# Low-rank conditioned linear layer, then an FP8-rounded feed-forward with residual

A Trainium2 kernel in raw Bass, and a series of changes to it. Each change is traced through the code, then its result is given.

The kernel normalises `cond`, runs a small MLP on the tensor engine, and multiplies its output by sixteen slices of `w2` to get two low-rank factors for each batch. Slices in `SPLIT` pass through `part_hi[i % 2]` (scalar engine) and `part_lo[i % 2]` (vector engine); slices in `WHOLE` are read straight from `y` with `h_whole`, and `w2_used` counts two increments per slice of either kind. `finish_factors` spreads the sums from banks 4 and 5 over the rows that are then copied into `a_stack` and `b_stack`, and each batch's layer, `base_sb` plus identity plus factor product, multiplies `x` in high and low parts. The result is scaled, rounded to FP8 steps by bit operations, multiplied by `w_q`, and added to `x`, which is reloaded for every batch but the last. Five hand-written engine programs run side by side, and semaphores, with each engine's own program order, order the buffers that share bytes, such as the `early`, `mid` and `late` sets and the parts of `y`.

## The inputs

The reference program's inputs, by name, type and shape:

~~~text
x: float32 [8, 1024, 512]
cond_1024: float32 [8, 512]
L0_cond_base_layer: float32 [512, 512]
L0_cond_w1: float32 [512, 512]
L0_cond_b1: float32 [512]
L0_cond_w2: float32 [512, 8192]
L0_cond_b2: float32 [8192]
L0_cond_ln_g: float32 [512]
L0_cond_ln_b: float32 [512]
L0_ffn_weight: float32 [512, 512]
L0_ffn_bias: float32 [512]
~~~

## The kernel

This version passes the check below.

~~~python
import concourse.bass as bass
from concourse import mybir
from contextlib import ExitStack
B, T, D = 8, 1024, 512
RANK = 8
P = 128
KC = D // P
N = 512
HALVES = T // N
CHUNK = KC * N
SIDES = 2
SLICES = SIDES * RANK
WHOLE = [5, 10]
SPLIT = [n for n in range(SLICES) if n not in WHOLE]
BR = B * RANK
QUAD = 32
PER_STACK = QUAD // RANK
STACKS = B // PER_STACK
LN_EPS = 1e-5
FP8_MAX = 448.0
HALF_STEP = 8.0
KEEP_MASK = -16
TO_SMALLEST_STEP = 1.5 * 2.0 ** (23 - 9)
def adaln_ffn(nc, x, cond, base, w1, b1, w2, b2, ln_g, ln_b, w, bias, out):
    f32, f32r, bf16, i16 = mybir.dt.float32, mybir.dt.float32r, mybir.dt.bfloat16, mybir.dt.int16
    ALU, ACT, AX = mybir.AluOpType, mybir.ActivationFunctionType, mybir.AxisListType
    LAST = B - 1
    ctx = ExitStack()
    with ctx:
        def sb(name, shape, dt, scope=ctx):
            return scope.enter_context(nc.sbuf_tensor(name, shape, dt))
        def sem(name):
            return ctx.enter_context(nc.semaphore(name))
        y = sb("y", [P, B, KC, T], f32)
        w_q = sb("w_q", [P, KC, D], bf16)
        ident = sb("ident", [P, P], f32)
        ones_row = sb("ones_row", [1, P], f32)
        rank_mask = sb("rank_mask", [P, B], f32)
        b1_col = sb("b1_col", [P, KC], f32)
        g_col = sb("g_col", [P, KC], f32)
        lb_col = sb("lb_col", [P, KC], f32)
        bias_col = sb("bias_col", [P, KC], f32)
        tile_max = sb("tile_max", [P, 2 * B * HALVES], f32)
        part_max = sb("part_max", [P, 1], f32)
        w_part_max = sb("w_part_max", [P, 1], f32)
        w_max = sb("w_max", [P, 1], f32)
        all_max = sb("all_max", [1, 1], f32)
        sc = sb("sc", [P, 10], f32)
        w_scale, w_unscale, y_scale, unscale = (sc[:, n:n + 1] for n in (2, 3, 6, 8))
        w1_sb = y[:, LAST, 0:2, :].rearrange("p a (k n) -> p (a k) n", n=D)
        cond_sb = y[0:B, LAST, 2, 0:D]
        early = ExitStack()
        with early:
            h_spread = sb("h_spread", [P, KC, RANK, P], f32r, early)
            b2_sb = sb("b2_sb", [RANK, SIDES, D], f32, early)
            spread_b2 = sb("spread_b2", [RANK, B, RANK], f32, early)
            spread_rows = sb("spread_rows", [P, STACKS, P // QUAD, QUAD], f32, early)
            ae = sb("ae", [B, D], f32, early)
            bands = sb("bands", [P, P // QUAD, STACKS, PER_STACK], f32, early)
            h_whole = sb("h_whole", [P, KC, len(WHOLE), BR], f32, early)
            ln_stats = sb("ln_stats", [B, nc.vector.BN_STATS_DIM], f32, early)
            ln_mv = sb("ln_mv", [B, nc.vector.BN_AGGR_DIM], f32, early)
            ln_s = sb("ln_s", [B, 3], f32, early)
            ae_t = sb("ae_t", [P, KC, B], f32, early)
            h_t = sb("h_t", [P, KC, B], f32, early)
            h_hi = sb("h_hi", [P, KC, B], f32r, early)
        mid = ExitStack()
        with mid:
            layer_hi = sb("layer_hi", [P, KC, D], f32r, mid)
            layer_lo = sb("layer_lo", [P, KC, D], f32r, mid)
            layer_sum = [sb(f"layer_sum{g}", [P, KC, D // 2], f32, mid) for g in range(2)]
            products = layer_sum[0][:, :, :].rearrange("p (s a) n -> p s (a n)", s=SIDES)
            base_sb = sb("base_sb", [P, KC, D], f32, mid)
            a_stack = sb("a_stack", [P, STACKS, D], f32r, mid)
            b_stack = sb("b_stack", [P, STACKS, D], f32r, mid)
            a_own = sb("a_own", [P, D], f32r, mid)
            part_hi, part_lo = zip(*[[sb(f"part_{which}{n}", [P, KC, N], f32r, mid) for which in ("hi", "lo")]
                                     for n in range(2)])
        late = ExitStack()
        with late:
            scaled = sb("scaled", [P, 2, T], f32, late)
            ffn = [scaled[:, j // 2, T // 2 * (j % 2):T // 2 * (j % 2 + 1)].bitcast(bf16) for j in range(KC)]
            pattern = sb("pattern", [P, 2, 2 * T], i16, late)
            resid_a = sb("resid_a", [P, 3, 2, T], f32, late)
            head = sb("head", [P, N], f32, late)
            resid_b = sb("resid_b", [P, 2, 2, T], f32, late)
            y_q = [sb(f"y_q{n}", [P, KC, T], bf16, late) for n in range(2)]
        ps = ctx.enter_context(nc.psum_tensor("ps", [P, 8, N], f32))
        ps_t, ps_h = ps[:, 0, :], ps[:, 1, :]
        PRODUCT_BANK = 4
        FACTOR_BANK = (6, 2)
        ps_bcast, ps_row = ps[:, 4, 0:1], ps[0:1, 4, P:2 * P]
        cond_in = sem("cond_in")
        small_in = sem("small_in")
        w1_in = sem("w1_in")
        b2_in = sem("b2_in")
        base_in = sem("base_in")
        w_in = sem("w_in")
        w2_in = [sem(f"w2_in{n}") for n in range(4)]
        x_in = [sem(f"x_in{n}") for n in range(2)]
        x0_in = sem("x0_in")
        resid_in = [sem(f"resid_in{n}") for n in range(2)]
        consts = sem("consts")
        spread_steps = sem("spread_steps")
        own = sem("own")
        ln_var = sem("ln_var")
        ln_std = sem("ln_std")
        ae_ready = sem("ae_ready")
        ae_moved = sem("ae_moved")
        ae_t_ready = sem("ae_t_ready")
        h_sum = sem("h_sum")
        h_ready = sem("h_ready")
        spread_ready = sem("spread_ready")
        w2_hi = sem("w2_hi")
        w2_lo = sem("w2_lo")
        w2_used = sem("w2_used")
        product_kept = sem("product_kept")
        factor_mm = sem("factor_mm")
        stack_hi = sem("stack_hi")
        stack_lo = sem("stack_lo")
        spread_zero = sem("spread_zero")
        head_kept = sem("head_kept")
        base_ready = sem("base_ready")
        own_ready = sem("own_ready")
        layer_mm = sem("layer_mm")
        layer_summed = sem("layer_summed")
        layer_hi_ready = sem("layer_hi_ready")
        layer_lo_ready = sem("layer_lo_ready")
        x_hi = sem("x_hi")
        x_lo = sem("x_lo")
        y_mm = sem("y_mm")
        y_kept = sem("y_kept")
        y_maxed = sem("y_maxed")
        wait_carrier = sem("wait_carrier")
        w_part_ready = sem("w_part_ready")
        w_max_ready = sem("w_max_ready")
        w_scale_ready = sem("w_scale_ready")
        w_scaled = sem("w_scaled")
        w_steps = sem("w_steps")
        w_q_ready = sem("w_q_ready")
        max_steps = sem("max_steps")
        part_max_ready = sem("part_max_ready")
        max_row = sem("max_row")
        all_max_ready = sem("all_max_ready")
        max_bcast = sem("max_bcast")
        scale_ready = sem("scale_ready")
        unscale_ready = sem("unscale_ready")
        y_scaled = sem("y_scaled")
        q_rounded = sem("q_rounded")
        q_cut = sem("q_cut")
        q_ready = sem("q_ready")
        ffn_mm = sem("ffn_mm")
        ffn_ready = sem("ffn_ready")
        added = sem("added")
        stored = sem("stored")
        def high_half(ap):
            return ap.bitcast(i16).rearrange("p k (n two) -> p k n two", two=2)[:, :, :, 1]
        def w2_slice(n):
            return y[:, n // 2, 2 * (n % 2):2 * (n % 2) + 2, :].rearrange("p a (k n) -> p (a k) n", n=N)
        def w2_half(n, j):
            return w2_slice(n)[:, 2 * j:2 * j + 2, :]
        w_stage = y[:, LAST, 0:2, :]
        w_pattern = y[:, LAST, 2:3, :].rearrange("p a n -> p (a n)").bitcast(i16).rearrange("p (k n) -> p k n", k=2)
        def resid(t, h):
            if isinstance(t, int) and t == 0:
                return y[:, LAST, 2 * h:2 * h + 2, :]
            if isinstance(t, int) and 2 * t + h < 7:
                half = 2 * t + h - 2
                return resid_a[:, half, :, :] if half < 3 else resid_b[:, half - 3, :, :]
            return y[:, t - 3, 0:2, :] if h else y[:, t - 4, 2:4, :]
        A_DONE = 9
        block = ctx.enter_context(nc.Block())
        @block.sync
        def _(sp):
            sp.dma_start(cond_sb, cond).then_inc(cond_in, 16)
            sp.dma_start(w1_sb, w1).then_inc(w1_in, 16)
            for dst, src in ((g_col[:, :], ln_g), (lb_col[:, :], ln_b),
                             (b1_col[:, :], b1), (bias_col[:, :], bias)):
                sp.dma_start(dst, src).then_inc(small_in, 16)
            sp.dma_start(b2_sb[:, :, :], b2).then_inc(b2_in, 16)
            for n in range(4):
                sp.dma_start(w2_slice(n), w2[n]).then_inc(w2_in[n], 16)
            for n in range(4, SLICES):
                sp.wait_ge(w2_in[n % 4], 16 * (n // 4))
                if n == SLICES - 2:
                    sp.wait_ge(spread_ready, 1)
                sp.dma_start(w2_slice(n), w2[n]).then_inc(w2_in[n % 4], 16)
            sp.wait_ge(w2_used, 4)
            sp.dma_start(y[:, 0, :, 0:N], x[0, :, :, 0:N]).then_inc(x_in[0], 16)
            sp.wait_ge(w2_used, 2 * WHOLE[-1] + 2)
            sp.dma_start(base_sb[:, :, :], base).then_inc(base_in, 16)
            sp.dma_start(y[:, 0, :, N:T], x[0, :, :, N:T]).then_inc(x0_in, 16)
            def load_x(b, par, before):
                sp.wait_ge(w2_used, 4 * b + 4)
                if before is not None:
                    sp.wait_ge(x_in[par], before)
                sp.dma_start(y[:, b, :, :], x[b]).then_inc(x_in[par], 16)
            load_x(1, 1, None)
            sp.wait_ge(w2_used, 2 * SLICES)
            sp.dma_start(w_stage, w).then_inc(w_in, 16)
            for b in range(2, B):
                if b == LAST:
                    sp.wait_ge(w_q_ready, 1)
                load_x(b, b % 2, 16 * (b // 2))
            sp.wait_ge(layer_hi_ready, 2 * B)
            sp.wait_ge(layer_lo_ready, 2 * B)
            def load_resid(t, h):
                sp.dma_start(resid(t, h), x[t - 1, :, 2 * h:2 * h + 2, :]).then_inc(resid_in[t % 2], 16)
            load_resid(1, 0)
            load_resid(1, 1)
            load_resid(2, 0)
            sp.wait_ge(y_mm, 4 * LAST + 2)
            load_resid(2, 1)
            sp.wait_ge(resid_in[1], 32)
            load_resid(3, 0)
            for t in range(B):
                if t + 3 < B:
                    sp.wait_ge(q_rounded, KC * (t + 1) + 2)
                    load_resid(t + 3, 1)
                if t + 4 < B:
                    sp.wait_ge(q_rounded, KC * (t + 1) + 4)
                    sp.wait_ge(resid_in[t % 2], 16 * (t + 2 + t % 2))
                    load_resid(t + 4, 0)
                for h in range(2):
                    if t < B - 1:
                        sp.wait_ge(added, 4 * t + 2 * h + 2)
                        sp.dma_start(out[t - 1 if t else LAST, :, 2 * h:2 * h + 2, :], resid(t, h)).then_inc(stored, 16)
            for j in range(KC):
                sp.wait_ge(added, 4 * LAST + j + 1)
                sp.dma_start(out[LAST - 1, :, j, :], resid(LAST, j // 2)[:, j % 2, :]).then_inc(stored, 16)
            sp.wait_ge(stored, 16 * (2 * (B - 1) + KC))
        @block.gpsimd
        def _(pool):
            pool.memset(ident[:, :], 0.0).then_inc(consts, 1)
            pool.memset(ones_row[:, :], 1.0).then_inc(consts, 1)
            pool.memset(bands[:, :, :, :], 1.0).then_inc(consts, 1)
            pool.memset(spread_b2[:, :, :], 0.0).then_inc(spread_steps, 1)
            pool.memset(spread_rows[:, :, :, :], 0.0).then_inc(spread_steps, 1)
            pool.wait_ge(consts, 3)
            pool.affine_select(out=ident[:, :], in_=ident[:, :], compare_op=ALU.not_equal, fill=1.0, base=0,
                               pattern=[[-1, P]], channel_multiplier=1).then_inc(consts, 1)
            pool.memset(h_spread[:, :, :, :].bitcast(f32), 0.0).then_inc(spread_zero, 1)
            pool.memset(h_whole[:, :, :, :], 0.0).then_inc(spread_zero, 1)
            pool.affine_select(out=bands[:, :, :, :], in_=bands[:, :, :, :], compare_op=ALU.is_ge, fill=0.0,
                               base=0, pattern=[[-QUAD, P // QUAD], [0, STACKS], [-RANK, PER_STACK]],
                               channel_multiplier=1).then_inc(consts, 1)
            pool.wait_ge(consts, 5)
            pool.affine_select(out=bands[:, :, :, :], in_=bands[:, :, :, :], compare_op=ALU.is_ge, fill=0.0,
                               base=RANK - 1, pattern=[[QUAD, P // QUAD], [0, STACKS], [RANK, PER_STACK]],
                               channel_multiplier=-1).then_inc(consts, 1)
            pool.wait_ge(spread_steps, 2)
            pool.affine_select(out=spread_b2[:, :, :], in_=spread_b2[:, :, :], compare_op=ALU.not_equal, fill=1.0,
                               base=0, pattern=[[0, B], [-1, RANK]], channel_multiplier=1)\
                .then_inc(spread_steps, 1)
            for part in range(2):
                pool.wait_ge(spread_steps, 3 + part)
                pool.affine_select(out=spread_rows[:, :, :, :], in_=spread_rows[:, :, :, :],
                                   compare_op=ALU.not_equal, fill=1.0, base=-BR * part,
                                   pattern=[[-QUAD, STACKS], [0, P // QUAD], [-1, QUAD]], channel_multiplier=1)\
                    .then_inc(spread_steps, 1)
            pool.wait_ge(w_part_ready, 1)
            pool.partition_all_reduce(w_max[:, :], w_part_max[:, :], P, bass.bass_isa.ReduceOp.max)\
                .then_inc(w_max_ready, 1)
        @block.scalar
        def _(act):
            act.wait_ge(ln_var, 1)
            act.activation(ln_s[:, 1:2], ln_s[:, 0:1], ACT.Sqrt).then_inc(ln_std, 1)
            def split_w2(i):
                n = SPLIT[i]
                act.wait_ge(w2_in[n % 4], 16 * (n // 4 + 1))
                for j in range(2):
                    if i >= 2:
                        act.wait_ge(w2_used, 2 * SPLIT[i - 2] + j + 1)
                    act.activation(part_hi[i % 2][:, 2 * j:2 * j + 2, :], w2_half(n, j), ACT.Copy).then_inc(w2_hi, 1)
            for i in range(2):
                split_w2(i)
            for m in range(KC):
                act.wait_ge(h_sum, KC)
                act.activation(h_t[:, m, :], ps_h[:, B * m:B * (m + 1)], ACT.Gelu,
                               bias=b1_col[:, m:m + 1]).then_inc(h_ready, 1)
            def keep_product(s):
                act.wait_ge(w2_used, 2 * RANK * (s + 1))
                act.activation(products[:, s, :], ps[:, PRODUCT_BANK + s, :], ACT.Copy).then_inc(product_kept, 1)
            def split_x(b, h, par):
                if isinstance(b, int) and b == 0:
                    act.wait_ge(w2_used, 2 * (SLICES - 1 + h))
                else:
                    act.wait_ge(y_mm, 4 * b + 2 * h - 2)
                if isinstance(b, int) and b == 0 and h == 1:
                    act.wait_ge(x0_in, 16)
                else:
                    act.wait_ge(x_in[par], 16 * ((b + 2 - par) // 2) if isinstance(b, int) else 8 * (b - par) + 16)
                act.activation(part_hi[h][:, :, :], y[:, b, :, N * h:N * (h + 1)], ACT.Copy).then_inc(x_hi, 1)
            def keep_y(b, h, g, first_bank, waited=False):
                if not waited:
                    act.wait_ge(y_mm, 4 * b + 2 * h + g + 1)
                    if not isinstance(b, int):
                        act.sem_inc(wait_carrier, 1)
                bank = first_bank + 2 * g
                act.activation(y[:, b, 2 * g:2 * g + 2, N * h:N * (h + 1)], ps[:, bank:bank + 2, :],
                               ACT.Copy).then_inc(y_kept, 1)
            def split_layer(b, g):
                act.wait_ge(layer_summed, 2 * b + g + 1)
                if not (isinstance(b, int) and b == 0):
                    act.wait_ge(y_mm, 4 * b - 1 + g)
                act.activation(layer_hi[:, :, D // 2 * g:D // 2 * (g + 1)], layer_sum[g][:, :, :],
                               ACT.Copy).then_inc(layer_hi_ready, 1)
            def batch(b, par):
                split_x(b, 1, par)
                keep_y(b, 0, 0, 4 * par)
                split_x(b + 1, 0, 1 - par)
                keep_y(b, 0, 1, 4 * par, waited=True)
                for g in range(2):
                    split_layer(b + 1, g)
                    keep_y(b, 1, g, 4 * par, waited=True)
            for i in range(2, A_DONE):
                split_w2(i)
            keep_product(0)
            split_w2(A_DONE)
            act.wait_ge(factor_mm, STACKS)
            act.activation(a_stack[:, :, :], ps[:, FACTOR_BANK[0]:FACTOR_BANK[0] + STACKS, :], ACT.Copy)\
                .then_inc(stack_hi, 1)
            for i in range(A_DONE + 1, len(SPLIT)):
                split_w2(i)
            split_x(0, 0, 0)
            keep_product(1)
            for s in range(STACKS):
                act.wait_ge(factor_mm, STACKS + s + 1)
                act.activation(b_stack[:, s, :], ps[:, FACTOR_BANK[1] + s, :], ACT.Copy).then_inc(stack_hi, 1)
            for g in range(2):
                split_layer(0, g)
            batch(0, 0)
            act.wait_ge(w_scale_ready, 1)
            act.activation(w_stage, w_stage, ACT.Copy, scale=w_scale).then_inc(w_scaled, 1)
            with act.Fori(0, (B - 2) // 2) as i:
                batch(2 * i + 1, 1)
                batch(2 * i + 2, 0)
            split_x(LAST, 1, 1)
            act.wait_ge(y_maxed, 4 * LAST + 1)
            act.activation(head[:, :], ps[:, 4, :], ACT.Copy).then_inc(head_kept, 1)
            def scale_y(t, h):
                act.activation(y[:, t - 1, 2 * h:2 * h + 2, :], y[:, t - 1, 2 * h:2 * h + 2, :], ACT.Copy,
                               scale=y_scale).then_inc(y_scaled, 1)
            def finish_ffn(t, j):
                act.wait_ge(ffn_mm, (1, 3, 3, 4)[j] if isinstance(t, int) and t == 0 else 4 * t + j + 1)
                if not (isinstance(t, int) and t == 0):
                    act.wait_ge(added, 4 * t + j - 3)
                act.activation(ffn[j], ps[:, 2 * j:2 * j + 2, :].rearrange("p a n -> p (a n)"), ACT.Identity,
                               bias=bias_col[:, j:j + 1], scale=unscale).then_inc(ffn_ready, 1)
            def second(t, last=False):
                if isinstance(t, int) and t == 0:
                    for j in range(KC):
                        finish_ffn(t, j)
                    for h in range(2):
                        scale_y(t + 2, h)
                    return
                for h in range(2):
                    finish_ffn(t, 2 * h)
                    finish_ffn(t, 2 * h + 1)
                    if not last:
                        scale_y(t + 2, h)
            act.wait_ge(scale_ready, 1)
            act.wait_ge(head_kept, 1)
            act.wait_ge(y_kept, 4 * LAST)
            for c in range(KC):
                if c >= 2:
                    act.wait_ge(q_rounded, c - 1)
                act.activation(scaled[:, c % 2, 0:N], head[:, :] if c == 0 else ps[:, 4 + c, :], ACT.Copy,
                               scale=y_scale).then_inc(y_scaled, 1)
                act.activation(scaled[:, c % 2, N:T], ps[:, c, :], ACT.Copy, scale=y_scale).then_inc(y_scaled, 1)
            for h in range(2):
                scale_y(1, h)
            act.wait_ge(unscale_ready, 1)
            second(0)
            with act.Fori(1, B - 2) as t:
                second(t)
            second(B - 2, last=True)
            second(LAST, last=True)
        @block.vector
        def _(dve):
            count = [0]
            def then(instruction):
                count[0] += 1
                instruction.then_inc(own, 1)
                dve.wait_ge(own, count[0])
            dve.wait_ge(cond_in, 16)
            then(dve.bn_stats(out=ln_stats[:, :], in_=cond_sb))
            then(dve.bn_aggr(out=ln_mv[:, :], in_=ln_stats[:, :]))
            dve.tensor_scalar(ln_s[:, 0:1], ln_mv[:, 1:2], LN_EPS, None, ALU.add).then_inc(ln_var, 1)
            dve.wait_ge(ln_std, 1)
            then(dve.reciprocal(ln_s[:, 2:3], ln_s[:, 1:2]))
            dve.tensor_scalar(ae[:, :], cond_sb, ln_mv[:, 0:1], ln_s[:, 2:3], ALU.subtract, ALU.mult)\
                .then_inc(ae_ready, 1)
            dve.wait_ge(small_in, 16 * 4)
            for k in range(KC):
                dve.wait_ge(ae_moved, KC)
                dve.tensor_scalar(ae_t[:, k, :], ps_t[:, B * k:B * (k + 1)], g_col[:, k:k + 1], lb_col[:, k:k + 1],
                                  ALU.mult, ALU.add).then_inc(ae_t_ready, 1)
            def split_w2(i, j):
                dve.wait_ge(w2_hi, 2 * i + j + 1)
                dve.tensor_tensor(part_lo[i % 2][:, 2 * j:2 * j + 2, :], w2_half(SPLIT[i], j),
                                  part_hi[i % 2][:, 2 * j:2 * j + 2, :].bitcast(f32), ALU.subtract).then_inc(w2_lo, 1)
            split_w2(0, 0)
            split_w2(0, 1)
            split_w2(1, 0)
            dve.wait_ge(h_ready, KC)
            then(dve.tensor_copy(h_hi[:, :, :], h_t[:, :, :]))
            dve.wait_ge(spread_zero, 2)
            for r in range(RANK):
                dve.tensor_copy(h_spread[:, :, r, r:BR:RANK], h_hi[:, :, :].bitcast(f32))
                last = dve.tensor_tensor(h_spread[:, :, r, BR + r:P:RANK], h_t[:, :, :], h_hi[:, :, :].bitcast(f32),
                                         ALU.subtract)
            for i, n in enumerate(WHOLE):
                last = dve.tensor_copy(h_whole[:, :, i, n % RANK:BR:RANK], h_t[:, :, :])
            last.then_inc(spread_ready, 1)
            dve.wait_ge(consts, 6)
            dve.tensor_reduce(rank_mask[:, :], bands[:, :, :, :].rearrange("p q s n -> p (s n) q"), AX.X, ALU.add)\
                .then_inc(own, 1)
            count[0] += 1
            def stack_low(stack, s, bank, first, rows):
                at = stack[first:first + rows, s, :]
                return dve.tensor_tensor(at, ps[first:first + rows, bank, :], at.bitcast(f32), ALU.subtract)
            def own_rows(b):
                stack = a_stack[:, b // PER_STACK, :] if isinstance(b, int) else \
                    a_stack[:, bass.ds(b // PER_STACK, 1), :].rearrange("p a n -> p (a n)")
                dve.tensor_scalar(a_own[:, :], stack.bitcast(f32), rank_mask[:, b:b + 1] if isinstance(b, int)
                                  else rank_mask[:, bass.ds(b, 1)], None, ALU.mult).then_inc(own_ready, 1)
            def split_x(b, h):
                dve.wait_ge(x_hi, 2 * b + h + 1)
                dve.tensor_tensor(part_lo[h][:, :, :], y[:, b, :, N * h:N * (h + 1)],
                                  part_hi[h][:, :, :].bitcast(f32), ALU.subtract).then_inc(x_lo, 1)
            def sum_layer(b, first_bank):
                for g in range(2):
                    dve.wait_ge(layer_mm, 2 * b + g + 1)
                    if not (isinstance(b, int) and b == 0):
                        dve.wait_ge(layer_hi_ready, 2 * b + g - 1)
                    bank = first_bank + 2 * g
                    dve.tensor_tensor(layer_sum[g][:, :, :], ps[:, bank:bank + 2, :].rearrange("p a (c n) -> p (a c) n", c=2),
                                      base_sb[:, :, D // 2 * g:D // 2 * (g + 1)],
                                      ALU.add).then_inc(layer_summed, 1)
            def split_layer(b, g):
                dve.wait_ge(layer_hi_ready, 2 * b + g + 1)
                dve.tensor_tensor(layer_lo[:, :, D // 2 * g:D // 2 * (g + 1)], layer_sum[g][:, :, :],
                                  layer_hi[:, :, D // 2 * g:D // 2 * (g + 1)].bitcast(f32), ALU.subtract)\
                    .then_inc(layer_lo_ready, 1)
            def max_y(b, h, g):
                if isinstance(b, int) and b == LAST:
                    dve.wait_ge(y_mm, 4 * b + 2 * h + g + 1)
                    bank = 4 * (1 - h) + 2 * g
                    src = ps[:, bank:bank + 2, :]
                else:
                    dve.wait_ge(y_kept, 4 * b + 2 * h + g + 1)
                    src = y[:, b, 2 * g:2 * g + 2, N * h:N * (h + 1)]
                at = 4 * b + 2 * h + g
                dve.tensor_reduce(tile_max[:, at:at + 1] if isinstance(b, int) else tile_max[:, bass.ds(at, 1)],
                                  src, AX.XY, ALU.max,
                                  apply_absolute_value=True).then_inc(y_maxed, 1)
            step = [0]
            def w_then(instruction):
                step[0] += 1
                instruction.then_inc(w_steps, 1)
                dve.wait_ge(w_steps, step[0])
            def weight_scale():
                dve.wait_ge(w_in, 16)
                dve.tensor_reduce(w_part_max[:, :], w_stage, AX.XY, ALU.max, apply_absolute_value=True)\
                    .then_inc(w_part_ready, 1)
                dve.wait_ge(w_max_ready, 1)
                w_then(dve.tensor_scalar(sc[:, 0:1], w_max[:, :], 1e-12, None, ALU.max))
                w_then(dve.reciprocal(sc[:, 1:2], sc[:, 0:1]))
                dve.tensor_scalar(w_scale, sc[:, 1:2], FP8_MAX, FP8_MAX, ALU.mult, ALU.min).then_inc(w_scale_ready, 1)
                dve.wait_ge(w_scale_ready, 1)
                dve.reciprocal(w_unscale, w_scale).then_inc(w_steps, 1)
                step[0] += 1
            def batch(b, par, last=False):
                if not last:
                    own_rows(b + 1)
                split_x(b, 1)
                if isinstance(b, int) and b == 0:
                    weight_scale()
                for g in range(2):
                    max_y(b, 0, g)
                if not last:
                    sum_layer(b + 1, 4 * (1 - par))
                    split_x(b + 1, 0)
                for g in range(2):
                    if not last:
                        split_layer(b + 1, g)
                    max_y(b, 1, g)
            split_w2(1, 1)
            for i in range(2, A_DONE + 1):
                for j in range(2):
                    split_w2(i, j)
            dve.wait_ge(stack_hi, 1)
            for q in (1, 3):
                last = stack_low(a_stack, slice(0, STACKS), slice(FACTOR_BANK[0], FACTOR_BANK[0] + STACKS), QUAD * q, QUAD)
            then(last)
            own_rows(0)
            for i in range(A_DONE + 1, len(SPLIT)):
                for j in range(2):
                    split_w2(i, j)
            dve.wait_ge(base_in, 16)
            for k in range(KC):
                last = dve.tensor_tensor(base_sb[:, k, P * k:P * (k + 1)], base_sb[:, k, P * k:P * (k + 1)],
                                         ident[:, :], ALU.add)
            last.then_inc(base_ready, 1)
            split_x(0, 0)
            for s in range(STACKS):
                dve.wait_ge(stack_hi, 1 + s + 1)
                stack_low(b_stack, s, FACTOR_BANK[1] + s, 2 * QUAD, 2 * QUAD).then_inc(stack_lo, 1)
            dve.wait_ge(base_ready, 1)
            sum_layer(0, 4)
            for g in range(2):
                split_layer(0, g)
            batch(0, 0)
            dve.wait_ge(w_scaled, 1)
            w_then(dve.tensor_scalar(w_pattern, high_half(w_stage), HALF_STEP, None, ALU.add))
            w_then(dve.tensor_scalar(w_pattern, w_pattern, KEEP_MASK, None, ALU.bitwise_and))
            dve.tensor_scalar(w_q[:, :, :].rearrange("p (a k) n -> p a (k n)", a=2), w_pattern.bitcast(bf16),
                              TO_SMALLEST_STEP, TO_SMALLEST_STEP, ALU.add, ALU.subtract).then_inc(w_q_ready, 1)
            with dve.Fori(0, (B - 2) // 2) as i:
                batch(2 * i + 1, 1)
                batch(2 * i + 2, 0)
            batch(LAST, LAST % 2, last=True)
            dve.wait_ge(y_maxed, 4 * B)
            dve.tensor_reduce(part_max[:, :], tile_max[:, :], AX.X, ALU.max).then_inc(part_max_ready, 1)
            dve.wait_ge(max_row, 1)
            dve.tensor_reduce(all_max[:, :], ps_row, AX.X, ALU.max).then_inc(all_max_ready, 1)
            dve.wait_ge(max_bcast, 1)
            dve.tensor_scalar(sc[:, 4:5], ps_bcast, 1e-12, None, ALU.max).then_inc(max_steps, 1)
            dve.wait_ge(max_steps, 1)
            dve.reciprocal(sc[:, 5:6], sc[:, 4:5]).then_inc(max_steps, 1)
            dve.wait_ge(max_steps, 2)
            dve.tensor_scalar(y_scale, sc[:, 5:6], FP8_MAX, FP8_MAX, ALU.mult, ALU.min).then_inc(scale_ready, 1)
            dve.wait_ge(scale_ready, 1)
            dve.reciprocal(sc[:, 7:8], y_scale).then_inc(max_steps, 1)
            dve.wait_ge(max_steps, 3)
            dve.tensor_scalar(unscale, sc[:, 7:8], w_unscale, None, ALU.mult).then_inc(unscale_ready, 1)
            def round_up(t, h):
                dve.wait_ge(q_ready, KC * t - KC + 2 * h + 2)
                dve.wait_ge(y_scaled, 2 * KC + 2 * (t - 1) + h + 1)
                dve.tensor_scalar(pattern[:, h, :].rearrange("p (k n) -> p k n", k=2),
                                  high_half(y[:, t - 1, 2 * h:2 * h + 2, :]), HALF_STEP, None,
                                  ALU.add).then_inc(q_rounded, 2)
            def cut(t, h):
                dve.wait_ge(q_rounded, KC * t + 2 * h + 2)
                dve.tensor_scalar(pattern[:, h, :], pattern[:, h, :], KEEP_MASK, None, ALU.bitwise_and)\
                    .then_inc(q_cut, 2)
            def small_steps(t, h, par):
                dve.wait_ge(q_cut, KC * t + 2 * h + 2)
                if h == 0 and not (isinstance(t, int) and t < 2):
                    dve.wait_ge(ffn_mm, 4 * t - 4)
                dve.tensor_scalar(y_q[par][:, 2 * h:2 * h + 2, :].rearrange("p k n -> p (k n)"),
                                  pattern[:, h, :].bitcast(bf16), TO_SMALLEST_STEP, TO_SMALLEST_STEP,
                                  ALU.add, ALU.subtract).then_inc(q_ready, 2)
            def add_x(t, j, par):
                if j == 0 and not (isinstance(t, int) and t == 0):
                    dve.wait_ge(resid_in[par], 16 * (t + par))
                dve.wait_ge(ffn_ready, 4 * t + j + 1)
                at = resid(t, j // 2)[:, j % 2, :]
                dve.tensor_tensor(at, at, ffn[j], ALU.add).then_inc(added, 1)
            def second(t, par, last=False):
                if not last:
                    for step_of in (round_up, cut):
                        for h in range(2):
                            step_of(t + 1, h)
                    for h in range(2):
                        small_steps(t + 1, h, 1 - par)
                for j in range(KC):
                    add_x(t, j, par)
            def piece(c):
                return pattern[:, c // 2, T * (c % 2):T * (c % 2 + 1)]
            def round_up_chunk(c):
                dve.wait_ge(y_scaled, 2 * c + 2)
                dve.tensor_scalar(piece(c).rearrange("p (a n) -> p a n", a=1),
                                  high_half(scaled[:, c % 2:c % 2 + 1, :]), HALF_STEP, None, ALU.add)\
                    .then_inc(q_rounded, 1)
            def cut_chunk(c):
                dve.wait_ge(q_rounded, c + 1)
                dve.tensor_scalar(piece(c), piece(c), KEEP_MASK, None, ALU.bitwise_and).then_inc(q_cut, 1)
            def small_steps_chunk(c):
                dve.wait_ge(q_cut, c + 1)
                dve.tensor_scalar(y_q[0][:, c, :], piece(c).bitcast(bf16), TO_SMALLEST_STEP, TO_SMALLEST_STEP,
                                  ALU.add, ALU.subtract).then_inc(q_ready, 1)
            round_up_chunk(0)
            cut_chunk(0)
            for c in range(1, KC):
                round_up_chunk(c)
                small_steps_chunk(c - 1)
                cut_chunk(c)
            small_steps_chunk(KC - 1)
            second(0, 0)
            second(1, 1)
            second(2, 0)
            second(3, 1)
            with dve.Fori(0, (B - 6) // 2) as i:
                second(2 * i + 4, 0)
                second(2 * i + 5, 1)
            second(6, 0)
            second(LAST, LAST % 2, last=True)
        @block.tensor
        def _(pe):
            pe.wait_ge(consts, 6)
            pe.wait_ge(ae_ready, 1)
            for k in range(KC):
                pe.matmul(ps_t[:, B * k:B * (k + 1)], ae[:, P * k:P * (k + 1)], ident[0:B, 0:B],
                          start=True, stop=True).then_inc(ae_moved, 1)
            pe.wait_ge(w1_in, 16)
            pe.wait_ge(ae_t_ready, KC)
            for m in range(KC):
                for k in range(KC):
                    last = pe.matmul(ps_h[:, B * m:B * (m + 1)], y[:, LAST, k // 2, D * (k % 2) + P * m:D * (k % 2) + P * (m + 1)], ae_t[:, k, :],
                                     start=(k == 0), stop=(k == KC - 1))
                last.then_inc(h_sum, 1)
            def finish_factors(side):
                pe.wait_ge(product_kept, side + 1)
                for s in range(STACKS):
                    pe.matmul(ps[:, FACTOR_BANK[side] + s, :], spread_rows[:, s, :, :].rearrange("p a n -> p (a n)"),
                              products[:, side, :], start=True, stop=True).then_inc(factor_mm, 1)
            pe.wait_ge(spread_ready, 1)
            for n in range(SLICES):
                side, r = n // RANK, n % RANK
                if n in WHOLE:
                    pe.wait_ge(w2_in[n % 4], 16 * (n // 4 + 1))
                for j in range(2):
                    if n in WHOLE:
                        for k in range(2 * j, 2 * j + 2):
                            last = pe.matmul(ps[0:BR, PRODUCT_BANK + side, :], h_whole[:, k, WHOLE.index(n), :],
                                             w2_slice(n)[:, k, :], start=False, stop=False)
                    else:
                        i = SPLIT.index(n)
                        pe.wait_ge(w2_lo, 2 * i + j + 1)
                        for k in range(2 * j, 2 * j + 2):
                            for part in (part_hi, part_lo):
                                last = pe.matmul(ps[:, PRODUCT_BANK + side, :], h_spread[:, k, r, :],
                                                 part[i % 2][:, k, :],
                                                 start=(r == 0 and k == 0 and part is part_hi),
                                                 stop=(r == RANK - 1 and k == KC - 1 and part is part_lo))
                    last.then_inc(w2_used, 1)
                if r == 1:
                    pe.wait_ge(b2_in, 16)
                    pe.wait_ge(spread_steps, 5)
                    pe.matmul(ps[0:BR, PRODUCT_BANK + side, :], spread_b2[:, :, :].rearrange("p a n -> p (a n)"),
                              b2_sb[:, side, :], start=False, stop=False)
                if n == SPLIT[A_DONE - 1]:
                    finish_factors(0)
            finish_factors(1)
            def layer(b, first_bank):
                stack = b_stack[:, b // PER_STACK, :] if isinstance(b, int) else \
                    b_stack[:, bass.ds(b // PER_STACK, 1), :].rearrange("p a n -> p (a n)")
                pe.wait_ge(own_ready, b + 1)
                for g in range(2):
                    if not (isinstance(b, int) and b < 2):
                        pe.wait_ge(y_kept, 4 * b - 5 + g)
                    cols = slice(D // 2 * g, D // 2 * (g + 1))
                    for c in range(KC):
                        at = ps[:, first_bank + 2 * g + c // 2, D // 2 * (c % 2):D // 2 * (c % 2 + 1)]
                        last = pe.matmul(at, a_own[:, P * c:P * (c + 1)], stack[:, cols], start=True, stop=True)
                    last.then_inc(layer_mm, 1)
            def x_layer(b, h, first_bank, last_tile=False):
                pe.wait_ge(x_lo, 2 * b + h + 1)
                for g in range(2):
                    if h == 0:
                        pe.wait_ge(layer_lo_ready, 2 * b + g + 1)
                    else:
                        pe.wait_ge(y_kept, 4 * b - 2 + g + 1 if last_tile else 4 * b + g + 1)
                    for m in range(2):
                        c = 2 * g + m
                        for k in range(KC):
                            w_hi = layer_hi[:, k, P * c:P * (c + 1)]
                            w_lo = layer_lo[:, k, P * c:P * (c + 1)]
                            for w_part, x_part in ((w_hi, part_hi), (w_hi, part_lo), (w_lo, part_hi)):
                                last = pe.matmul(ps[:, first_bank + c, :], w_part, x_part[h][:, k, :],
                                                 start=(k == 0 and w_part is w_hi and x_part is part_hi),
                                                 stop=(k == KC - 1 and w_part is w_lo))
                    last.then_inc(y_mm, 1)
            def batch(b, par, last=False):
                x_layer(b, 0, 4 * par)
                if not last:
                    layer(b + 1, 4 * (1 - par))
                x_layer(b, 1, 4 * (1 - par if last else par), last_tile=last)
            pe.wait_ge(stack_lo, 1)
            layer(0, 4)
            pe.wait_ge(stack_lo, STACKS)
            batch(0, 0)
            with pe.Fori(0, (B - 2) // 2) as i:
                batch(2 * i + 1, 1)
                batch(2 * i + 2, 0)
            batch(LAST, LAST % 2, last=True)
            pe.wait_ge(part_max_ready, 1)
            pe.wait_ge(head_kept, 1)
            pe.matmul(ps_row, part_max[:, :], ident[:, :], start=True, stop=True).then_inc(max_row, 1)
            pe.wait_ge(all_max_ready, 1)
            pe.matmul(ps_bcast, ones_row[:, :], all_max[:, :], start=True, stop=True).then_inc(max_bcast, 1)
            def add_chunk(par, j, k):
                for h in range(HALVES):
                    last = pe.matmul(ps[:, 2 * j + h, :], w_q[:, k, P * j:P * (j + 1)],
                                     y_q[par][:, k, N * h:N * (h + 1)], start=(k == 0), stop=(k == KC - 1))
                if k == KC - 1:
                    last.then_inc(ffn_mm, 1)
            def second(t, par):
                pe.wait_ge(q_ready, KC * t + KC)
                for j in range(KC):
                    pe.wait_ge(ffn_ready, 4 * t + j - 3)
                    for k in range(KC):
                        add_chunk(par, j, k)
            pe.wait_ge(w_q_ready, 1)
            pe.wait_ge(y_scaled, 4)
            for k in range(KC):
                pe.wait_ge(q_ready, k + 1)
                for j in (0, 2):
                    add_chunk(0, j, k)
            pe.wait_ge(y_scaled, 2 * KC)
            for j in (1, 3):
                for k in range(KC):
                    add_chunk(0, j, k)
            with pe.Fori(0, (B - 2) // 2) as i:
                second(2 * i + 1, 1)
                second(2 * i + 2, 0)
            second(LAST, LAST % 2)
def kernel(x, cond_1024, L0_cond_base_layer, L0_cond_w1, L0_cond_b1, L0_cond_w2, L0_cond_b2, L0_cond_ln_g,
           L0_cond_ln_b, L0_ffn_weight, L0_ffn_bias):
    import numpy as np
    import concourse.bacc as bacc
    from concourse.bass_utils import run_bass_kernel_spmd
    def rows(a):
        a = np.asarray(a)
        return a.reshape(KC, P, -1).transpose(1, 0, 2)
    def column(a):
        return np.asarray(a).reshape(KC, P).T
    w2 = np.asarray(L0_cond_w2)
    b2 = np.asarray(L0_cond_b2)
    arrays = {
        "x": np.asarray(x).reshape(B, T, KC, P).transpose(0, 3, 2, 1),
        "cond": np.asarray(cond_1024),
        "base": rows(L0_cond_base_layer),
        "w1": rows(L0_cond_w1),
        "b1": column(L0_cond_b1),
        "w2": w2.reshape(KC, P, SIDES, D, RANK).transpose(2, 4, 1, 0, 3).reshape(SLICES, P, KC, D),
        "b2": b2.reshape(SIDES, D, RANK).transpose(2, 0, 1),
        "ln_g": column(L0_cond_ln_g),
        "ln_b": column(L0_cond_ln_b),
        "w": rows(np.asarray(L0_ffn_weight).T),
        "bias": column(L0_ffn_bias),
    }
    arrays = {f"in_{k}": np.ascontiguousarray(v) for k, v in arrays.items()}
    nc = bacc.Bacc("TRN2", target_bir_lowering=False, num_devices=1)
    args = [nc.dram_tensor(k, v.shape, mybir.dt.from_np(v.dtype), kind="ExternalInput").ap()
            for k, v in arrays.items()]
    out = nc.dram_tensor("out", (B, P, KC, T), mybir.dt.float32, kind="ExternalOutput").ap()
    adaln_ffn(nc, *args, out)
    got = run_bass_kernel_spmd(nc, [arrays], core_ids=[0]).results[0]["out"]
    return np.ascontiguousarray(got.transpose(0, 3, 2, 1).reshape(B, T, D))
~~~

## The check

Each version is built for the chip and then run in the instruction-level simulator with its race detector on. The run must end, and the outputs must be finite and agree with the reference within bounds. A version can fail by a data race (a PSUM bank conflict among them), a semaphore race, a deadlock, NaN or inf, wrong values, a read of memory that it has not written, or a refusal by the build. The simulator fills memory that was never written with NaN and refuses most reads of bytes that still belong to an earlier tile.

## Change 1, to the kernel above

~~~diff
--- before.py
+++ after.py
@@ -10,7 +10,7 @@
 CHUNK = KC * N
 SIDES = 2
 SLICES = SIDES * RANK
-WHOLE = [5, 10]
+WHOLE = [3, 6, 10, 12]
 SPLIT = [n for n in range(SLICES) if n not in WHOLE]
 BR = B * RANK
 QUAD = 32
@@ -168,7 +168,7 @@
                 half = 2 * t + h - 2
                 return resid_a[:, half, :, :] if half < 3 else resid_b[:, half - 3, :, :]
             return y[:, t - 3, 0:2, :] if h else y[:, t - 4, 2:4, :]
-        A_DONE = 9
+        A_DONE = 8
         block = ctx.enter_context(nc.Block())
         @block.sync
         def _(sp):
~~~

The change makes four slices, 3, 6, 10 and 12, whole instead of two, which leaves twelve split slices and enlarges `h_whole`, and lowers `A_DONE` to 8. Two things are to be checked: whether the load of `base_sb` starts only after the last read of the larger `h_whole`, and whether `part_hi[0]` and `part_hi[1]` are free when `split_x` first writes them for batch 0.

`WHOLE[-1]` is 12, so the load of `base_sb` waits for `w2_used` 26. Each slice, whole or split, adds two increments in slice order, and the Trainium skill ("TensorE: Matmul & The Clock Gate") states that matmuls complete in program order. Count 26 therefore shows slices 0 to 12 done, and slice 12 is the last reader of `h_whole`. That buffer takes 4,096 bytes a partition, and `ae_t`, `h_t` and `h_hi` behind it are read before the tensor engine starts slice 0.

`SPLIT` is 0, 1, 2, 4, 5, 7, 8, 9, 11, 13, 14, 15. Index 10 is slice 14 in `part_hi[0]`, and index 11 is slice 15 in `part_hi[1]`. `split_x(0, 0)` waits for 30, which is slice 14 used, and `split_x(0, 1)` for 32, which is slice 15. Each count also follows the vector engine's reads through `w2_lo`.

`SPLIT[7]` is 9, and `split_w2(8)`, ahead of the `factor_mm` wait, needs 18, given by slice 8. Slices 7 and 15 are split, so both product groups get their `stop`.

Verdict: it passes the check.

Result: the version passed the check.

## Change 2, to the kernel above

~~~diff
--- before.py
+++ after.py
@@ -10,7 +10,7 @@
 CHUNK = KC * N
 SIDES = 2
 SLICES = SIDES * RANK
-WHOLE = [5, 10]
+WHOLE = [5, 12]
 SPLIT = [n for n in range(SLICES) if n not in WHOLE]
 BR = B * RANK
 QUAD = 32
~~~

The change makes slice 12 whole in place of slice 10, so that slice 10 is split and the load of `base_sb` waits for a later count of `w2_used`. Two things are to be checked: whether that load still follows every read of the early buffers under `base_sb`, `h_whole` included, and whether `SPLIT[A_DONE - 1]` still places `finish_factors(0)` where `product_kept` can be reached.

`WHOLE[-1]` is 12, so `sp.wait_ge(w2_used, 2 * WHOLE[-1] + 2)` waits for 26. `w2_used` rises twice per slice, and counts 25 and 26 belong to slice 12, whose matmuls are the last to read `h_whole`. The buffers after it, such as `ae_t`, `h_t` and `h_hi`, are read by the MLP matmuls and by the vector engine's spreading before `spread_ready`, and the tensor engine waits for `spread_ready` ahead of slice 0. Count 26 therefore follows every read under `base_sb`.

`SPLIT` is 0 to 4, 6 to 11, 13, 14, 15, so `SPLIT[8]` is 9. The scalar engine's index 8 needs at most `2 * SPLIT[6] + 2` = 16, and `keep_product(0)` needs 16, both given by slice 7. Then `split_w2(9)` needs at most 18, given by slice 8. Slice 9 waits for `w2_lo` 18, from index 8, so the tensor engine reaches `finish_factors(0)` and finds `product_kept` raised.

The fourteen split slices end with slice 14 in `part_hi[0]` and slice 15 in `part_hi[1]`, which match the waits of 30 and 32 in `split_x`.

Verdict: it passes the check.

Result: the version passed the check.

## Change 3, to the kernel above

~~~diff
--- before.py
+++ after.py
@@ -10,7 +10,7 @@
 CHUNK = KC * N
 SIDES = 2
 SLICES = SIDES * RANK
-WHOLE = [5, 10]
+WHOLE = [4, 10]
 SPLIT = [n for n in range(SLICES) if n not in WHOLE]
 BR = B * RANK
 QUAD = 32
@@ -191,12 +191,14 @@
             sp.dma_start(base_sb[:, :, :], base).then_inc(base_in, 16)
             sp.dma_start(y[:, 0, :, N:T], x[0, :, :, N:T]).then_inc(x0_in, 16)
             def load_x(b, par, before):
-                sp.wait_ge(w2_used, 4 * b + 4)
+                sp.wait_ge(w2_hi, 4 * b + 4)
+                sp.wait_ge(w2_lo, 4 * b + 4)
                 if before is not None:
                     sp.wait_ge(x_in[par], before)
                 sp.dma_start(y[:, b, :, :], x[b]).then_inc(x_in[par], 16)
             load_x(1, 1, None)
-            sp.wait_ge(w2_used, 2 * SLICES)
+            sp.wait_ge(w2_hi, 2 * SLICES)
+            sp.wait_ge(w2_lo, 2 * SLICES)
             sp.dma_start(w_stage, w).then_inc(w_in, 16)
             for b in range(2, B):
                 if b == LAST:
@@ -204,23 +206,20 @@
                 load_x(b, b % 2, 16 * (b // 2))
             sp.wait_ge(layer_hi_ready, 2 * B)
             sp.wait_ge(layer_lo_ready, 2 * B)
-            def load_resid(t, h):
-                sp.dma_start(resid(t, h), x[t - 1, :, 2 * h:2 * h + 2, :]).then_inc(resid_in[t % 2], 16)
-            load_resid(1, 0)
-            load_resid(1, 1)
-            load_resid(2, 0)
-            sp.wait_ge(y_mm, 4 * LAST + 2)
-            load_resid(2, 1)
-            sp.wait_ge(resid_in[1], 32)
-            load_resid(3, 0)
+            for h in range(2):
+                sp.dma_start(resid(1, h), x[0, :, 2 * h:2 * h + 2, :]).then_inc(resid_in[1], 16)
+            sp.dma_start(resid(2, 0), x[1, :, 0:2, :]).then_inc(resid_in[0], 16)
+            sp.wait_ge(y_mm, 4 * B)
+            sp.dma_start(resid(2, 1), x[1, :, 2:4, :]).then_inc(resid_in[0], 16)
+            def load_resid(t):
+                for h in range(2):
+                    sp.wait_ge(q_rounded, KC * (t - 2) + 2 * h + 2)
+                    if h == 0:
+                        sp.wait_ge(resid_in[t % 2], 16 * (t - 2 + t % 2))
+                    sp.dma_start(resid(t, h), x[t - 1, :, 2 * h:2 * h + 2, :]).then_inc(resid_in[t % 2], 16)
             for t in range(B):
-                if t + 3 < B:
-                    sp.wait_ge(q_rounded, KC * (t + 1) + 2)
-                    load_resid(t + 3, 1)
-                if t + 4 < B:
-                    sp.wait_ge(q_rounded, KC * (t + 1) + 4)
-                    sp.wait_ge(resid_in[t % 2], 16 * (t + 2 + t % 2))
-                    load_resid(t + 4, 0)
+                if 3 <= t + 3 < B:
+                    load_resid(t + 3)
                 for h in range(2):
                     if t < B - 1:
                         sp.wait_ge(added, 4 * t + 2 * h + 2)
@@ -240,7 +239,6 @@
             pool.affine_select(out=ident[:, :], in_=ident[:, :], compare_op=ALU.not_equal, fill=1.0, base=0,
                                pattern=[[-1, P]], channel_multiplier=1).then_inc(consts, 1)
             pool.memset(h_spread[:, :, :, :].bitcast(f32), 0.0).then_inc(spread_zero, 1)
-            pool.memset(h_whole[:, :, :, :], 0.0).then_inc(spread_zero, 1)
             pool.affine_select(out=bands[:, :, :, :], in_=bands[:, :, :, :], compare_op=ALU.is_ge, fill=0.0,
                                base=0, pattern=[[-QUAD, P // QUAD], [0, STACKS], [-RANK, PER_STACK]],
                                channel_multiplier=1).then_inc(consts, 1)
~~~

The change makes slice 4 whole instead of 5, gates `load_x` and the load of `w_stage` on `w2_hi` and `w2_lo` instead of `w2_used`, reorders the residual loads, and drops the memset of `h_whole`. Two things are to be checked: whether `w2_hi` and `w2_lo` can reach the counts that the sync engine waits for, and whether `spread_zero` reaches 2 with `h_whole` fully written before its use.

`w2_hi` and `w2_lo` rise twice for each split slice. `SPLIT` has 14 entries, so each ends at 28, while the sync engine asks both for `2 * SLICES`, 32. That wait can never be met, but the sync engine stands earlier: before loading slice 14 it waits for `spread_ready` at 1.

`spread_zero` had two increments, one from the memset of `h_spread` and one from that of `h_whole`. The second is deleted, so the semaphore stops at 1, and the columns of `h_whole` outside the copied ranks would stay unwritten. The vector engine still runs `dve.wait_ge(spread_zero, 2)` after `h_hi` and stops there.

`spread_ready` is raised only after that wait, so it stays at 0. The tensor engine waits for it ahead of slice 0, which leaves `w2_used` at 0. The scalar engine, at `split_w2(2)`, waits for `w2_used` 1. The Pool engine has issued its memsets and selects and waits for `w_part_ready`, which the vector engine raises later. All five engines stop here, before the count of 32 is ever tested.

Verdict: it deadlocks.

Result: the version deadlocked.

~~~text
DeadlockException: Deadlock detected!
simulate(): machine quiescent with 20 timeline(s) still parked — deadlock:
  core 0 I-1216: parked on SemWait { wait: SyncWait { sync_type: semaphore, id: 125, ant_name: Some("spread_ready"), wait_mode: sem_ge_imm, wait_value: Some(1), wait_reg: None }, receive_overhead_ns: 12 }
  core 0 I-2096: parked on DeviceAcquire { device: Engine { engine: Pool, component: WAIT_STAGE }, role: OTHER, parts: DeviceParts { mask: 65535, mode: 0 } }
  core 0 I-221: parked on SemWait { wait: SyncWait { sync_type: semaphore, id: 147, ant_name: Some("w_part_ready"), wait_mode: sem_ge_imm, wait_value: Some(1), wait_reg: None }, receive_overhead_ns: 35 }
[cut]
~~~
